# A change to a kernel

A Trainium2 kernel in raw Bass. Each change is traced through the code before it is run; then its result is given, and at the end why.

## The inputs

From the reference program:

~~~python
kernel_name = 'mk_seq_preln_d1_jaxref_r8_a25073'
_drawn_inputs = setup_inputs
def setup_inputs(seed: int=0):
    np.random.seed(seed)
    _w = jnp.asarray
    def _L0_attn_setup():
        import jax, jax.numpy as jnp
        import numpy as np
        N_HEADS = 16
        N_KV_HEADS = 4
        HEAD_DIM = 128
        D_MODEL = 256
        SINK = 4
        WINDOW = 32
        B, T = (2, 256)
        def _sink_window_mask(t: int) -> jnp.ndarray:
            pos = jnp.arange(t)
            q = pos[:, None]
            k = pos[None, :]
            return (k <= q) & ((k < SINK) | (k >= q - WINDOW + 1))
        def _masked_softmax(scores: jnp.ndarray, mask: jnp.ndarray) -> jnp.ndarray:
            floor = jnp.finfo(scores.dtype).min
            ms = jnp.where(mask, scores, floor)
            row_max = jnp.max(ms, axis=-1, keepdims=True)
            row_max = jnp.where(jnp.isfinite(row_max), row_max, jnp.zeros_like(row_max))
            ex = jnp.exp(ms - row_max) * mask.astype(scores.dtype)
            denom = jnp.maximum(jnp.sum(ex, axis=-1, keepdims=True), 1e-09)
            return ex / denom
        key = jax.random.key(seed)
        k0, k1, k2, k3, k4 = jax.random.split(key, 5)
        s = 1.0 / np.sqrt(D_MODEL)
        return {'x': jax.random.normal(k0, (B, T, D_MODEL), dtype=jnp.float32), 'wq': jax.random.normal(k1, (N_HEADS * HEAD_DIM, D_MODEL), dtype=jnp.float32) * s, 'wk': jax.random.normal(k2, (N_KV_HEADS * HEAD_DIM, D_MODEL), dtype=jnp.float32) * s, 'wv': jax.random.normal(k3, (N_KV_HEADS * HEAD_DIM, D_MODEL), dtype=jnp.float32) * s, 'wo': jax.random.normal(k4, (D_MODEL, N_HEADS * HEAD_DIM), dtype=jnp.float32) * s}
    _L0_attn_in = _L0_attn_setup()
    def _L0_ffn_setup():
        import jax, jax.numpy as jnp
        import numpy as np
        QMAX = 127.0
        QMIN = -128.0
        key = jax.random.key(seed)
        k1, k2, k3 = jax.random.split(key, 3)
        B, N, D, O = (4, 512, 256, 256)
        x = jax.random.normal(k1, (B, N, D), dtype=jnp.float32)
        weight = jax.random.normal(k2, (O, D), dtype=jnp.float32)
        bias = jax.random.normal(k3, (O,), dtype=jnp.float32)
        return {'x': x, 'weight': weight, 'bias': bias}
    _L0_ffn_in = _L0_ffn_setup()
    _d = {'L0_attn_x': _L0_attn_in['x'], 'L0_attn_wq': _L0_attn_in['wq'], 'L0_attn_wk': _L0_attn_in['wk'], 'L0_attn_wv': _L0_attn_in['wv'], 'L0_attn_wo': _L0_attn_in['wo'], 'L0_ffn_weight': _L0_ffn_in['weight'], 'L0_ffn_bias': _L0_ffn_in['bias']}
    _x0 = _d['L0_attn_x']
    _d['L0_attn_x'] = jax.random.normal(jax.random.fold_in(jax.random.key(seed), 1), (16, 256, 256), dtype=_x0.dtype)
    del _x0
    return _d
def setup_inputs(seed=0):
    import zlib
    import numpy as np
    out = dict(_drawn_inputs(seed))
    spreads = {}
    factors = {}
    for name, (base, spread) in spreads.items():
        noise = np.random.default_rng([zlib.crc32(name.encode()), seed]).standard_normal(out[name].shape)
        drawn = base * np.exp(spread * noise) if base else spread * noise
        out[name] = jnp.asarray(drawn.astype(out[name].dtype))
    for name, factor in factors.items():
        out[name] = (out[name] * factor).astype(out[name].dtype)
    return out
~~~

## The kernel

This version passes the check below. Parts that the changes do not touch are left out, as marked.

~~~python
from contextlib import ExitStack
import concourse.bass as bass
from concourse import mybir
F32 = mybir.dt.float32
F16 = mybir.dt.float16
BF16 = mybir.dt.bfloat16
I32 = mybir.dt.int32
ALU = mybir.AluOpType
ACT = mybir.ActivationFunctionType
AX = mybir.AxisListType
B, T, D = 16, 256, 256
H, KV, HD = 16, 4, 128
NT = 9
STEP, WIN, KEYS = 28, 32, 64
P_UP = 32768.0
MAGIC = 12582912.0
NU = B * KV
CHUNKS = [(0, 8), (8, 9)]
PAIRS = [(0, 0), (0, 1), (1, 0)]
BANK_Q = (0, 1)
BANK_S = (2, 3)
BANK_PT, BANK_KV = 2, 3
BANK_O = (4, 5)
BANK_F = 6
BANK_OUT = 7
KV_TILE = ((0, 0), (1, 0), (1, 1), (0, 1))
def q0_of(s):
    return 0 if s == 0 else STEP * s + 4
# ... lines 29 to 44 left out
WINDOW_COPIES = 2 * len(window_pieces()) + 2
def build(nc, x_d, wq_d, wk_d, wv_d, wo_d, wf_d, bias_d, mask_d, idh_d, idb_d, idf_d, out_d):
    with ExitStack() as ctx:
        def sb(name, shape, dt):
            return ctx.enter_context(nc.sbuf_tensor(name, shape, dt))
        def sem(name):
            return ctx.enter_context(nc.semaphore(name))
        X = sb("X", [128, 2 * B, D], F32)
        WqT = sb("WqT", [128, 2, 2, H * HD], F16)
        WkT = sb("WkT", [128, 2, 2, KV * HD], F16)
# ... lines 55 to 65 left out
        wo32 = pool16[:, :].bitcast(F32).rearrange("p (g n) -> p g n", g=KV)
# ... lines 67 to 94 left out
        VW = [VW0[:, :, :, :],
# ... lines 96 to 101 left out
        E = sb("E", [128, 2, NT, KEYS], F32)
        Pn = small[:, :, 0:NT * KEYS].rearrange("p u (s k) -> p u s k", k=KEYS)
        PP = sb("PP", [128, 2, NT, 2, KEYS], F16)
        PT = sb("PT", [128, 2, 1024], F16)
        OT = pool16[:, 0:4096].rearrange("p (u l h t) -> p u l h t", u=2, l=2, h=4)
# ... lines 107 to 116 left out
        ps = ctx.enter_context(nc.psum_tensor("ps", [128, 8, 512], F32))
        banks = [ps[:, i, :] for i in range(8)]
        def half(i, dt):
            return banks[i].bitcast(dt)
# ... lines 121 to 132 left out
        peak, w_h, ln_h = sem("peak"), sem("w_h"), sem("ln_h")
        k_h, v_h, q_h, expd = sem("k_h"), sem("v_h"), sem("q_h"), sem("expd")
        p_h, o_h = sem("p_h"), sem("o_h")
        cst_ok, ln_st, ln_xn, xt_ok = sem("cst_ok"), sem("ln_st"), sem("ln_xn"), sem("xt_ok")
        am_s = sem("am_s")
        w_s, w_l, w_mo, osc_ok, esc_ok = sem("w_s"), sem("w_l"), sem("w_mo"), sem("osc_ok"), sem("esc_ok")
        k_l, v_l, q_l = sem("k_l"), sem("v_l"), sem("q_l")
        s_m, s_mx, p_r = sem("s_m"), sem("s_mx"), sem("p_r")
# ... lines 141 to 143 left out
        f_t, f_y, f_z, wf_s, p_dve = sem("f_t"), sem("f_y"), sem("f_z"), sem("wf_s"), sem("p_dve")
        z_ok, ld_z = sem("z_ok"), sem("ld_z")
# ... lines 146 to 148 left out
        W_ORDER = ("k", "v", "q0", "q1", "q2", "q3", "o0", "o1", "o2", "o3")
        L_ORDER = ("k", "q0", "v", "q1", "q2", "q3", "o0", "o1", "o2", "o3")
        def w_at(name, j):
            return 2 * W_ORDER.index(name) + j + 1
        def l_at(name, j=1):
            return 2 * L_ORDER.index(name) + j + 1
        W_BANKS = {"k": (4, 5), "v": (6, 7), "q0": (0, 1), "q1": (4, 5), "q2": (4, 5), "q3": (4, 5),
                   "o0": (6, 1), "o1": (6, 1), "o2": (6, 1), "o3": (6, 1)}
        W_INTO = {"k": (WkT, 0, 4), "v": (WvT, 0, 5), "q0": (WqT, 0, 0), "q1": (WqT, 512, 1),
                  "q2": (WqT, 1024, 2), "q3": (WqT, 1536, 3)}
        def w_halves(name, j):
# ... lines 160 to 166 left out
        def w_bank(name, j):
            return banks[W_BANKS[name][j]][:, :].rearrange("p (k r) -> p k r", k=2)
        SETS = {"kv": (0, 4, 6, 2), "q0": (1, 0, 1, 3), "q": (2, 1, 4, 6), "o": (3, 6, 7, None)}
        def am_bank(name):
            return banks[BANK_OUT if name == "o" else BANK_S[0]]
# ... lines 172 to 179 left out
            dst = [bass.AP(Qs, ((p * 2 + l) * NT * 128) + 64 * f, [[4 * NT * 128, 128], [32, 2], [128, NT], [1, 32]])
                   for l in range(2)]
            return src, dst
        def k_views(b, f):
            src = bass.AP(ps, 512 * BANK_KV, [[4096, 128], [256, 2], [STEP, 8], [1, KEYS - 4]])
            snk = bass.AP(ps, 512 * BANK_KV, [[4096, 128], [256, 2], [0, 8], [1, 4]])
            return src, snk, [Kw[:, b % 2, 2 * f:2 * f + 2, l] for l in range(2)]
        def v_bank(b, t):
            return {(0, 0): 6, (0, 1): 7, (1, 1): 6}.get((b, t), BANK_KV)
        def o_view(j):
            return banks[BANK_O[j]][:, :].rearrange("p (h q) -> p h q", h=4), slice(128 * j, 128 * j + 128)
        def o_h_at(u, j):
            return 2 * (u - (u > NU - 3)) + j + 1
        def at(lag, t):
            return (t - lag) // KV if t >= lag and (t - lag) % KV == 0 and (t - lag) // KV < B else None
        block = ctx.enter_context(nc.Block())
# ... lines 196 to 249 left out
        def _(pe):
            def w_transpose(name, src, js=(0, 1)):
                for j in js:
                    for n in range(4):
                        if name[0] == "o":
                            piece = src[:, (n % 2) * 512 + (2 * j + n // 2) * 128:(n % 2) * 512 + (2 * j + n // 2) * 128 + 128]
                        else:
                            piece = src[:, (2 * j + n % 2) * D + (n // 2) * 128:(2 * j + n % 2) * D + (n // 2) * 128 + 128]
                        t = pe.transpose(banks[W_BANKS[name][j]][:, n * 128:n * 128 + 128], piece, idf[:, :])
                    t.then_inc(w_ps, 1)
# ... lines 260 to 268 left out
            def maxima_out(name):
                n, c0, c1, _ = SETS[name]
                m = c1 - c0
                pe.wait_ge(am_s, 2 * n + 2)
                pe.matmul(am_bank(name)[:, 128:128 + m], ones[0:m, :], dg[0:m, 0:m], start=True, stop=True).then_inc(am_ps, 1)
            def wo_transpose(g):
                pe.wait_ge(ld_o[g], 16)
                if g == 1:
                    pe.wait_ge(v_l, 4)
                elif g:
                    pe.wait_ge(w_l, l_at(f"o{g - 1}", 0))
                w_transpose(f"o{g}", wo32[:, g, :], (0,))
                pe.wait_ge(q_l, 2 * (g + 2) + 2)
                w_transpose(f"o{g}", wo32[:, g, :], (1,))
            def x_transpose(b):
                pe.wait_ge(ln_l, b + 1)
                if b == 1:
                    pe.wait_ge(v_l, 1)
                elif b == 2:
                    pe.wait_ge(w_l, l_at("o2", 0))
                elif b == 3:
                    pe.wait_ge(wf_s, 13)
                elif b > 3:
                    pe.wait_ge(f_y, 2 * (b - 3))
                i = BANK_KV if b == 0 else BANK_F
                v = half(i, F16).rearrange("p (k l t) -> p k l t", k=2, l=2)
                for k in range(2):
                    for l in range(2):
                        for t in range(2):
                            a = pe.transpose(v[:, k, l, t * 128:t * 128 + 128], xhl[:, t, l, k * 128:k * 128 + 128], idh[:, :])
                a.then_inc(xt_ps, 1)
            def k_fill(b, f):
                for j in range(2):
                    g = 2 * f + j
                    n = 0
                    for k in range(2):
                        for wl, xl in PAIRS:
                            n += 1
                            a = pe.matmul(banks[BANK_KV][:, j * 256:j * 256 + 256], WkT[:, k, wl, g * 128:g * 128 + 128],
                                          xT[:, b % 2, k, xl, :], start=(n == 1), stop=(n == 6))
                a.then_inc(k_ps, 1)
            def v_fill(b, t):
                n = 0
                for k in range(2):
                    for xl, wl in PAIRS:
                        n += 1
                        a = pe.matmul(banks[v_bank(b, t)][:, :], xT[:, b % 2, k, xl, t * 128:t * 128 + 128], WvT[:, k, wl, :],
                                      start=(n == 1), stop=(n == 6))
                a.then_inc(v_ps, 1)
            def q_fill(u, f):
                b, g = divmod(u, KV)
                if u:
                    pe.wait_ge(q_l, 2 * (u - 1) + f + 1)
                if b == 0:
                    pe.wait_ge(w_l, l_at(f"q{g}"))
                if f == 1 and 3 <= u <= 6:
                    pe.wait_ge(w_l, l_at(f"o{u - 3}"))
                if f == 0 and g == 0:
                    pe.wait_ge(xt_ok, b + 1)
                if f == 0 and u == 9:
                    pe.wait_ge(wf_s, 14)
                for j in range(2):
                    h = 4 * g + 2 * f + j
                    n = 0
                    for k in range(2):
                        for wl, xl in PAIRS:
                            n += 1
                            a = pe.matmul(banks[BANK_Q[f]][:, j * 256:j * 256 + 256], WqT[:, k, wl, h * 128:h * 128 + 128],
                                          xT[:, b % 2, k, xl, :], start=(n == 1), stop=(n == 6))
                a.then_inc(q_ps, 1)
            def scores(u):
                b, g = divmod(u, KV)
                p = u % 2
                pe.wait_ge(q_l, 2 * u + 2)
                if g in (0, 2):
                    pe.wait_ge(k_l, 2 * b + g // 2 + 1)
                for c, (s0, s1) in enumerate(CHUNKS):
                    if c == 0 and u == 0:
                        pe.wait_ge(w_s, S_Q)
                    elif c == 0 and u == NU - 1:
                        pe.wait_ge(s_m, u)
                    elif c == 0 and u > 1:
                        pe.wait_ge(pt_ok, u - 1)
                    if c == 1 and u == 0:
                        pe.wait_ge(k_l, 1)
                    if c == 1 and u > 0:
                        kv_free(u - 1)
                    for s in range(s0, s1):
                        w = max(s - 1, 0)
                        for n, (ql, kl) in enumerate(PAIRS):
                            a = pe.matmul(banks[BANK_S[c]][:, (s - s0) * KEYS:(s - s0 + 1) * KEYS],
                                          Qs[:, p, ql, s * 128:s * 128 + 128], Kw[:, b % 2, g, kl, w, :],
                                          start=(n == 0), stop=(n == 2))
                    a.then_inc(s_ps, 1)
            def kv_free(t):
                if t < 3:
                    pe.wait_ge((k_l, k_l, v_l)[t], (2, 3, 3)[t])
                elif t // KV + 1 < B:
                    kind, n = KV_TILE[t % KV]
                    pe.wait_ge(v_l if kind else k_l, 2 * (t // KV + 1) + n + 1)
                else:
                    pe.wait_ge(s_m, t + 1)
            def kv_fill(t):
                b, g = divmod(t, KV)
                pe.wait_ge(s_m, t + 1)
                if t == 0:
                    k_fill(0, 1)
                elif t == 1:
                    pe.wait_ge(xt_ok, 2)
                    k_fill(1, 0)
                elif t == 2:
                    v_fill(1, 0)
                    pe.wait_ge(w_l, l_at("o0", 0))
                    v_fill(1, 1)
                else:
                    if g == 0:
                        pe.wait_ge(xt_ok, b + 2)
                    kind, n = KV_TILE[g]
                    (v_fill if kind else k_fill)(b + 1, n)
            def p_transpose(u):
                p = u % 2
                pe.wait_ge(p_l, u + 1) if u < NU - 1 else pe.wait_ge(p_dve, 2)
                if u < NU - 2:
                    pe.wait_ge(s_m, u + 2 if u < NU - 3 else NU)
                else:
                    pe.wait_ge(pt_ok, u)
                v = half(BANK_PT, F16).rearrange("p (h q) -> p h q", h=4)
                for s in reversed(range(NT)):
                    a = pe.transpose(v[:, :, STEP * s:STEP * s + 32], PP[:, p, s].rearrange("p l k -> p (l k)"), idh[:, :])
                a.then_inc(pt_ps, 1)
            def pv(u, j):
                b, g = divmod(u, KV)
                if j == 0:
                    pe.wait_ge(pt_ok, u + 1)
                    if g == 0:
                        pe.wait_ge(vw[b % 2], 16 * WINDOW_COPIES * (b // 2 + 1))
                        if b == 0:
                            pe.wait_ge(z_ok, 1)
                        if b == 1:
                            pe.wait_ge(ld_z, 16)
                if u:
                    pe.wait_ge(o_l, 2 * u + j - 1)
                for s, c0, c1 in output_pieces(j):
                    w = max(s - 1, 0)
                    o = banks[BANK_O[j]][:, :].rearrange("p (h q) -> p h q", h=4)[:, :, c0 - 128 * j:c1 - 128 * j]
                    pt = PT[:, u % 2].rearrange("p (h q) -> p h q", h=4)[:, :, c0:c1]
                    pe.matmul(o, VW[b % 2][:, w, 0, g * 128:g * 128 + 128], pt, start=True, stop=False)
                    a = pe.matmul(o, VW[b % 2][:, w, 1, g * 128:g * 128 + 128], pt, start=False, stop=True)
                a.then_inc(o_ps, 1)
            def out_proj(u, h0=0, h1=4):
                b, g = divmod(u, KV)
                p = u % 2
                if h0 == 0:
                    pe.wait_ge(o_l, 2 * u + 2)
                    if b == 0:
                        pe.wait_ge(w_l, l_at(f"o{g}"))
                    if g == 0 and b:
                        pe.wait_ge(f_x2, b)
# ... lines 427 to 435 left out
                    a.then_inc(out_ps, 1)
            def ffn_t(b):
                pe.wait_ge(f_xq, b + 1)
                if b:
                    pe.wait_ge(f_y, 2 * b)
                v = half(BANK_F, BF16)[:, 0:512].rearrange("p (k t) -> p k t", k=2)
                for k in range(2):
                    for t in range(2):
                        a = pe.transpose(v[:, k, t * 128:t * 128 + 128], xq[:, t, k * 128:k * 128 + 128], idb[:, :])
                a.then_inc(ft_ps, 1)
            def ffn_mm(b):
                pe.wait_ge(f_t, b + 1)
                if b == 0:
                    pe.wait_ge(wf_s, 13)
                for t in range(2):
                    for k in range(2):
                        a = pe.matmul(banks[BANK_F][:, t * 256:t * 256 + 256], xqT[:, k, t * 128:t * 128 + 128],
                                      WfT[:, k, :], start=(k == 0), stop=(k == 1))
                a.then_inc(fm_ps, 1)
            def ffn_weights():
                v = half(BANK_F, BF16)[:, 0:512].rearrange("p (k o) -> p k o", k=2)
                pe.wait_ge(wf_s, 12)
                pe.wait_ge(ld_idb, 16)
                for k in range(2):
                    for t in range(2):
                        a = pe.transpose(v[:, k, t * 128:t * 128 + 128], wfi[:, t, k * 128:k * 128 + 128], idb[:, :])
                a.then_inc(wf_ps, 1)
                pe.wait_ge(q_l, 2 * 8 + 1)
                pe.matmul(banks[0][:, 0:256], ones[:, :], diag[:, :, :].rearrange("p t o -> p (t o)"),
                          start=True, stop=True).then_inc(wf_ps, 1)
            pe.wait_ge(ld_idf, 16)
# ... lines 467 to 486 left out
            w_transpose("q1", big[:, 1, :])
            pe.wait_ge(w_l, l_at("v"))
            v_fill(0, 0)
            v_fill(0, 1)
            for t in range(NU - 2):
                b, g = divmod(t, KV)
                back, more = t > 1, b + 1 < B
                last, mm = at(9, t), at(10, t)
                scores(t)
                if more and g == 0:
                    x_transpose(b + 1)
                if t == 1:
                    pe.wait_ge(v_l, 2)
                    columns_up("o")
                q_fill(t + 1, 0)
                if back:
                    pv(t - 2, 0)
                    pv(t - 2, 1)
                if mm is not None:
                    ffn_mm(mm)
                if t == 1:
                    maxima_out("o")
                q_fill(t + 1, 1)
                if t < 2:
                    pe.wait_ge(w_l, l_at(f"q{t + 1}"))
                    pe.wait_ge(ld_q[t + 2], 16)
                    w_transpose(f"q{t + 2}", big[:, t + 2, :])
                if t == 7:
                    ffn_weights()
                if more:
                    kv_fill(t)
                if last is not None:
                    ffn_t(last)
                if t > 0:
                    p_transpose(t - 1)
                if back:
                    if t == 2:
# ... lines 524 to 530 left out
            q_fill(u + 1, 1)
            pv(u - 2, 0)
            pv(u - 2, 1)
            ffn_mm(B - 3)
            scores(u + 1)
            p_transpose(u - 1)
            out_proj(u - 2)
            pv(u - 1, 0)
            pv(u - 1, 1)
            p_transpose(u)
            out_proj(u - 1, 0, 2)
# ... lines 542 to 554 left out
        def _(act):
            def weight_sum(n, dst, src, loaded):
                act.wait_ge(loaded, 16)
                if n:
                    act.wait_ge(peak, n)
                act.activation(mag[:, :], src, ACT.Abs, accum_out=dst).then_inc(peak, 1)
            def w_high(name):
                for j in range(2):
                    hi, _, c = w_halves(name, j)
                    act.wait_ge(w_ps, w_at(name, j))
                    act.wait_ge(w_s, {4: S_KV, 5: S_KV, 0: S_Q0, 6: S_O}.get(c, S_Q))
                    act.activation(hi, w_bank(name, j), ACT.Copy, scale=up[:, c:c + 1]).then_inc(w_h, 1)
            def ln_split(b):
                act.wait_ge(ln_xn, 2 * b + 2)
                if b:
                    act.wait_ge(xt_ps, b)
                act.activation(xhl[:, :, 0, :], xn[:, :, :], ACT.Copy).then_inc(ln_h, 1)
            def k_high(b, f):
                src, snk, dst = k_views(b, f)
                act.wait_ge(k_ps, 2 * b + f + 1)
                act.activation(dst[0][:, :, :, 4:KEYS], src, ACT.Copy)
                act.activation(dst[0][:, :, :, 0:4], snk, ACT.Copy).then_inc(k_h, 1)
            def v_high(b, t):
# ... lines 578 to 580 left out
                act.activation(Vn[:, t, 0, :], banks[v_bank(b, t)][:, :], ACT.Copy).then_inc(v_h, 1)
            def q_high(u, f):
                src, dst = q_views(u % 2, f)
                act.wait_ge(q_ps, 2 * u + f + 1)
                act.activation(dst[0], src, ACT.Copy).then_inc(q_h, 1)
            def exps(u):
                p = u % 2
                act.wait_ge(s_d, u + 1)
                if u == 0:
                    act.wait_ge(esc_ok, 1)
                act.activation(E[:, p], Sm[:, p], ACT.Exp, scale=esc[:, u % KV:u % KV + 1]).then_inc(expd, 1)
            def x_evac(b):
                act.wait_ge(xt_ps, b + 1)
                act.activation(xT[:, b % 2].rearrange("p k l t -> p (k l t)"),
                               half(BANK_KV if b == 0 else BANK_F, F16), ACT.Copy).then_inc(xt_ok, 1)
            def pt_evac(u):
                act.wait_ge(pt_ps, u + 1)
                act.activation(PT[:, u % 2], half(BANK_PT, F16), ACT.Copy).then_inc(pt_ok, 1)
            def ffn_t_evac(b):
                act.wait_ge(ft_ps, b + 1)
                if b:
                    act.wait_ge(fm_ps, b)
                act.activation(xqT[:, :, :], half(BANK_F, BF16)[:, 0:512].rearrange("p (k t) -> p k t", k=2),
                               ACT.Copy).then_inc(f_t, 1)
            def p_high(u):
                p = u % 2
                if u < NU - 1:
                    act.wait_ge(p_n, u + 1)
                else:
                    act.wait_ge(p_dve, 1)
                if u > 1:
                    act.wait_ge(pt_ps, u - 1)
                act.activation(PP[:, p, :, 0, :], Pn[:, p], ACT.Copy).then_inc(p_h, 1)
            def o_high(u, j):
                src, cols = o_view(j)
                act.wait_ge(o_ps, 2 * u + j + 1)
                if j == 0 and u > 1:
                    act.wait_ge(out_ps, u - 1)
                act.activation(OT[:, u % 2, 0, :, cols], src, ACT.Copy, scale=1.0 / P_UP).then_inc(o_h, 1)
# ... lines 620 to 638 left out
            for t in range(NU - 2):
                b, g = divmod(t, KV)
                before, back, more, last = t > 0, t > 1, b + 1 < B, at(9, t)
                if more and g == 0:
                    x_evac(b + 1)
                q_high(t + 1, 0)
                if back:
                    o_high(t - 2, 0)
                    o_high(t - 2, 1)
                if before:
                    p_high(t - 1)
                exps(t)
                q_high(t + 1, 1)
                if t == 0:
                    w_high("q2")
                if t == 1:
                    w_high("q3")
                if t == 2 or (g == 1 and t > 1 and b + 2 < B):
                    ln_split(b + 2)
                if t == 0:
                    k_high(0, 1)
                elif t == 1:
# ... lines 661 to 664 left out
                elif more:
                    kind, n = KV_TILE[g]
                    (v_high if kind else k_high)(b + 1, n)
                if last is not None:
                    ffn_t_evac(last)
                if before:
                    pt_evac(t - 1)
                if t == 0:
                    for n in range(1, KV):
                        weight_sum(6 + n, amo[:, n:n + 1], wo32[:, n, :], ld_o[n])
                if 1 <= t <= 4:
# ... lines 676 to 696 left out
        def _(dve):
            def ln_stats(b):
                p = b % 2
                dve.wait_ge(ld_x[b], 16)
                for t in range(2):
                    dve.bn_stats(st[:, p, t, :], X[:, 2 * b + t, :]).then_inc(ln_st, 1)
                    dve.wait_ge(ln_st, 4 * b + 2 * t + 1)
                    dve.bn_aggr(mv[:, p, t, :], st[:, p, t, :]).then_inc(ln_st, 1)
# ... lines 705 to 712 left out
            def k_low(b, f):
                src, snk, dst = k_views(b, f)
                dve.wait_ge(k_h, 2 * b + f + 1)
                dve.tensor_tensor(dst[1][:, :, :, 4:KEYS], src, dst[0][:, :, :, 4:KEYS], ALU.subtract)
                dve.tensor_tensor(dst[1][:, :, :, 0:4], snk, dst[0][:, :, :, 0:4], ALU.subtract).then_inc(k_l, 1)
            def v_low(b, t):
                dve.wait_ge(v_h, 2 * b + t + 1)
                dve.tensor_tensor(Vn[:, t, 1, :], banks[v_bank(b, t)][:, :], Vn[:, t, 0, :], ALU.subtract).then_inc(v_l, 1)
            def q_low(u, f):
                src, dst = q_views(u % 2, f)
                dve.wait_ge(q_h, 2 * u + f + 1)
                dve.tensor_tensor(dst[1], src, dst[0], ALU.subtract).then_inc(q_l, 1)
# ... lines 725 to 733 left out
            def probs(u):
                p = u % 2
                dve.wait_ge(expd, u + 1)
                dve.tensor_reduce(sm[:, p, :], E[:, p], AX.X, ALU.add).then_inc(p_r, 1)
                dve.wait_ge(p_r, 3 * u + 1)
                dve.tensor_scalar(sg[:, p, :], sm[:, p, :], 1e-9, 1.0 / P_UP, ALU.max, ALU.mult).then_inc(p_r, 1)
                dve.wait_ge(p_r, 3 * u + 2)
                dve.reciprocal(rr[:, p, :], sg[:, p, :]).then_inc(p_r, 1)
            def o_high(u, j):
                src, cols = o_view(j)
                dve.wait_ge(o_ps, 2 * u + j + 1)
                if j == 0:
                    dve.wait_ge(out_ps, u - 1)
                dve.tensor_scalar(OT[:, u % 2, 0, :, cols], src, 1.0 / P_UP, None, ALU.mult).then_inc(o_h2, 1)
            def o_low(u, j):
                src, cols = o_view(j)
                if u == NU - 3:
                    dve.wait_ge(o_h2, j + 1)
                else:
                    dve.wait_ge(o_h, o_h_at(u, j))
                dve.scalar_tensor_tensor(OT[:, u % 2, 1, :, cols], src, 1.0 / P_UP, OT[:, u % 2, 0, :, cols],
                                         ALU.mult, ALU.subtract).then_inc(o_l, 1)
            def ffn_residual(b):
                x2 = X[:, 2 * b:2 * b + 2, :]
                dve.wait_ge(out_ps, KV * b + 4)
                if b == 0:
                    dve.wait_ge(osc_ok, 1)
                dve.scalar_tensor_tensor(x2, banks[BANK_OUT][:, :].rearrange("p (t d) -> p t d", t=2), osc[:, 0:1],
                                         x2, ALU.mult, ALU.add).then_inc(f_x2, 1)
            def ffn_stats(b):
                dve.wait_ge(f_x2, b + 1)
                for t in range(2):
                    dve.bn_stats(st2[:, t, :], X[:, 2 * b + t, :]).then_inc(f_st, 1)
                    dve.wait_ge(f_st, 4 * b + 2 * t + 1)
                    dve.bn_aggr(mv2[:, t, :], st2[:, t, :]).then_inc(f_st, 1)
# ... lines 769 to 787 left out
            def ffn_out(b):
                dve.wait_ge(fm_ps, b + 1)
                if b:
                    dve.wait_ge(f_o, 2 * b - 1)
                for t in range(2):
                    dve.scalar_tensor_tensor(y[:, t, :], banks[BANK_F][:, t * 256:t * 256 + 256], fx[:, 2 + t:3 + t],
                                             wsrow[:, :], ALU.mult, ALU.mult).then_inc(f_y, 1)
                    if b == B - 1:
                        dve.wait_ge(f_y, 2 * b + t + 1)
                        dve.wait_ge(f_xb, 1)
                        dve.tensor_tensor(yo[:, b % 2, t, :], yo[:, b % 2, t, :], y[:, t, :], ALU.add).then_inc(f_z, 1)
            def maxima(name):
                n, c0, c1, _ = SETS[name]
                m = c1 - c0
                dve.wait_ge(am_ps, 2 * n + 1)
                dve.tensor_reduce(top[0:m, :], am_bank(name)[0:m, 0:128], AX.X, ALU.max).then_inc(am_s, 1)
                dve.wait_ge(am_s, 2 * n + 1)
                dve.tensor_scalar(dg[0:m, 0:m], idf[0:m, 0:m], top[0:m, 0:1], None, ALU.mult).then_inc(am_s, 1)
# ... lines 806 to 817 left out
            def w_low(name):
                for j in range(2):
                    hi, lo, c = w_halves(name, j)
                    dve.wait_ge(w_h, w_at(name, j))
                    dve.scalar_tensor_tensor(lo, w_bank(name, j), up[:, c:c + 1], hi, ALU.mult, ALU.subtract).then_inc(w_l, 1)
# ... lines 823 to 847 left out
            def ffn_weights():
                dve.wait_ge(wf_ps, 1)
                dve.tensor_copy(WfT[:, :, :], half(BANK_F, BF16)[:, 0:512].rearrange("p (k o) -> p k o", k=2)).then_inc(wf_s, 1)
                dve.wait_ge(wf_ps, 2)
                dve.tensor_copy(wsrow[:, :], banks[0][:, 0:256]).then_inc(wf_s, 1)
# ... lines 853 to 876 left out
            for t in range(NU - 2):
# ... lines 878 to 885 left out
                    dve.wait_ge(peak, 10)
                    dve.tensor_reduce(am[:, 6:7], amo[:, :], AX.X, ALU.max).then_inc(w_mo, 1)
                    maxima("o")
                q_low(t + 1, 0)
                if t == 1:
                    scales("o")
                    dve.wait_ge(w_s, S_O)
                    dve.tensor_tensor(osc[:, :], dn[:, 5:6], dn[:, 6:7], ALU.mult).then_inc(osc_ok, 1)
                if done is not None:
                    ffn_residual(done)
                if back:
                    o_low(t - 2, 0)
                    o_low(t - 2, 1)
                probs(t)
                q_low(t + 1, 1)
                if t == 0:
                    w_low("q2")
                if t == 1:
                    w_low("q3")
                if done is not None:
                    ffn_stats(done)
                if norm is not None:
                    ffn_norm(norm)
# ... lines 909 to 911 left out
                    ln_stats(b + 2)
                if t == 2 or (g == 1 and t > 1 and b + 2 < B):
                    ln_norm(b + 2)
                if mm is not None:
                    ffn_out(mm)
                if t == 5:
                    ffn_weight_scale()
                if t == 6:
                    ffn_weight_round()
                if t == 7:
                    ffn_weights()
                if t == 0:
                    k_low(0, 1)
                elif t == 1:
                    k_low(1, 0)
                elif t == 2:
                    v_low(1, 0)
                    v_low(1, 1)
                elif more:
                    kind, n = KV_TILE[g]
                    (v_low if kind else k_low)(b + 1, n)
                if 1 <= t <= 4:
                    w_low(f"o{t - 1}")
            u = NU - 2
# ... lines 936 to 939 left out
                o_low(u - 2, j)
            probs(u)
            q_low(u + 1, 1)
            ffn_out(B - 3)
            ffn_stats(B - 2)
            s_max(u + 1)
            for j in range(2):
                o_high(u - 1, j)
                o_low(u - 1, j)
            probs(u + 1)
            p = (u + 1) % 2
            dve.wait_ge(p_r, 3 * NU)
            dve.wait_ge(p_l, NU - 2)
            dve.tensor_tensor(Pn[:, p], E[:, p], rr[:, p, :].unsqueeze(2).to_broadcast([128, NT, KEYS]),
                              ALU.mult).then_inc(p_dve, 1)
            dve.wait_ge(p_h, NU)
            dve.tensor_tensor(PP[:, p, :, 1, :], Pn[:, p], PP[:, p, :, 0, :], ALU.subtract).then_inc(p_dve, 1)
            ffn_norm(B - 2)
# ... lines 958 to 969 left out
        def _(pool):
            def ln_rstd(b):
                p = b % 2
                pool.wait_ge(ln_st, 4 * b + 4)
                pool.tensor_tensor(rs[:, p, :, 1], mv[:, p, :, 1], cst[:, 0:2], ALU.add).then_inc(ln_rs, 1)
                pool.wait_ge(ln_rs, 2 * b + 1)
                pool.tensor_tensor(rs[:, p, :, 0], rs[:, p, :, 1], cst[:, 2:4], ALU.pow).then_inc(ln_rs, 1)
            def ln_low(b):
                pool.wait_ge(ln_h, b + 1)
                pool.tensor_tensor(xhl[:, :, 1, :], xn[:, :, :], xhl[:, :, 0, :], ALU.subtract).then_inc(ln_l, 1)
            def f_rstd(b):
                pool.wait_ge(f_st, 4 * b + 4)
                pool.tensor_tensor(rs2[:, :, 1], mv2[:, :, 1], cst[:, 0:2], ALU.add).then_inc(f_rs, 1)
                pool.wait_ge(f_rs, 2 * b + 1)
                pool.tensor_tensor(rs2[:, :, 0], rs2[:, :, 1], cst[:, 2:4], ALU.pow).then_inc(f_rs, 1)
            def s_shift(u):
                p = u % 2
                pool.wait_ge(s_mx, u + 1)
                pool.tensor_tensor(Sm[:, p], Sm[:, p], mx[:, p, :].unsqueeze(2).to_broadcast([128, NT, KEYS]),
                                   ALU.subtract).then_inc(s_d, 1)
            def p_norm(u):
                p = u % 2
                pool.wait_ge(p_r, 3 * u + 3)
                if u > 1:
                    pool.wait_ge(p_l, u - 1)
                pool.tensor_tensor(Pn[:, p], E[:, p], rr[:, p, :].unsqueeze(2).to_broadcast([128, NT, KEYS]),
                                   ALU.mult).then_inc(p_n, 1)
            def p_low(u):
                p = u % 2
                pool.wait_ge(p_h, u + 1)
                pool.tensor_tensor(PP[:, p, :, 1, :], Pn[:, p], PP[:, p, :, 0, :], ALU.subtract).then_inc(p_l, 1)
# ... lines 1001 to 1005 left out
            def ffn_store(b):
                pool.wait_ge(f_y, 2 * b + 2)
                add_bias(b, y[:, :, :]).then_inc(f_o, 1)
                pool.wait_ge(f_o, 2 * b + 1)
                pool.tensor_tensor(yo[:, b % 2], yo[:, b % 2], X[:, 2 * b:2 * b + 2, :], ALU.add).then_inc(f_o, 1)
# ... lines 1011 to 1015 left out
            for t in range(NU - 2):
                b, g = divmod(t, KV)
                done, kept = at(6, t), at(11, t)
                if t:
                    p_norm(t - 1)
                s_shift(t)
                if t:
                    p_low(t - 1)
                if kept is not None:
                    ffn_store(kept)
                if t == 3 or (g == 2 and t > 2 and b + 2 < B):
                    ln_low(b + 2)
                if done is not None:
                    f_rstd(done)
                if g == 0 and b + 2 < B:
                    ln_rstd(b + 2)
            p_norm(NU - 3)
            s_shift(NU - 2)
            p_low(NU - 3)
            ffn_store(B - 3)
            f_rstd(B - 2)
            s_shift(NU - 1)
# ... lines 1038 to 1054 left out
_INS = ["L0_attn_x", "L0_attn_wq", "L0_attn_wk", "L0_attn_wv", "L0_attn_wo", "L0_ffn_weight", "L0_ffn_bias"]
def kernel(**inputs):
# ... lines 1057 to 1066 left out
    for name, a, dt in given:
        arrays[f"in_{name}"] = a
        args.append(nc.dram_tensor(f"in_{name}", a.shape, dt, kind="ExternalInput").ap())
    args.append(nc.dram_tensor("out_0", (B, T, D), F32, kind="ExternalOutput").ap())
# ... lines 1071 to 1074 left out
~~~

## The check

Each version is built for the chip and then run in the instruction-level simulator with its race detector on. The run must end, and the outputs must be finite and agree with the reference within bounds. A version can fail by a data race, a semaphore race, a deadlock, NaN or inf, wrong values, a read of memory that it has not written, or a refusal by the build. The simulator fills memory that was never written with NaN and refuses most reads of bytes that still belong to an earlier tile.

## Change 1, to the kernel above

~~~diff
--- before.py
+++ after.py
@@ -19,9 +19,10 @@
 PAIRS = [(0, 0), (0, 1), (1, 0)]
 BANK_Q = (0, 1)
 BANK_S = (2, 3)
-BANK_PT, BANK_KV = 2, 3
+BANK_PT = 2
+BANK_F = 3
 BANK_O = (4, 5)
-BANK_F = 6
+BANK_KV = 6
 BANK_OUT = 7
 KV_TILE = ((0, 0), (1, 0), (1, 1), (0, 1))
 def q0_of(s):
@@ -153,7 +154,7 @@
         def l_at(name, j=1):
             return 2 * L_ORDER.index(name) + j + 1
         W_BANKS = {"k": (4, 5), "v": (6, 7), "q0": (0, 1), "q1": (4, 5), "q2": (4, 5), "q3": (4, 5),
-                   "o0": (6, 1), "o1": (6, 1), "o2": (6, 1), "o3": (6, 1)}
+                   "o0": (0, 1), "o1": (0, 1), "o2": (0, 1), "o3": (0, 1)}
         W_INTO = {"k": (WkT, 0, 4), "v": (WvT, 0, 5), "q0": (WqT, 0, 0), "q1": (WqT, 512, 1),
                   "q2": (WqT, 1024, 2), "q3": (WqT, 1536, 3)}
         def w_halves(name, j):
@@ -180,12 +181,14 @@
             dst = [bass.AP(Qs, ((p * 2 + l) * NT * 128) + 64 * f, [[4 * NT * 128, 128], [32, 2], [128, NT], [1, 32]])
                    for l in range(2)]
             return src, dst
+        def k_bank(b, f):
+            return BANK_F if (b, f) == (0, 0) else BANK_KV
         def k_views(b, f):
-            src = bass.AP(ps, 512 * BANK_KV, [[4096, 128], [256, 2], [STEP, 8], [1, KEYS - 4]])
-            snk = bass.AP(ps, 512 * BANK_KV, [[4096, 128], [256, 2], [0, 8], [1, 4]])
+            src = bass.AP(ps, 512 * k_bank(b, f), [[4096, 128], [256, 2], [STEP, 8], [1, KEYS - 4]])
+            snk = bass.AP(ps, 512 * k_bank(b, f), [[4096, 128], [256, 2], [0, 8], [1, 4]])
             return src, snk, [Kw[:, b % 2, 2 * f:2 * f + 2, l] for l in range(2)]
         def v_bank(b, t):
-            return {(0, 0): 6, (0, 1): 7, (1, 1): 6}.get((b, t), BANK_KV)
+            return {(0, 1): BANK_OUT, (1, 1): BANK_F}.get((b, t), BANK_KV)
         def o_view(j):
             return banks[BANK_O[j]][:, :].rearrange("p (h q) -> p h q", h=4), slice(128 * j, 128 * j + 128)
         def o_h_at(u, j):
@@ -273,25 +276,13 @@
                 pe.matmul(am_bank(name)[:, 128:128 + m], ones[0:m, :], dg[0:m, 0:m], start=True, stop=True).then_inc(am_ps, 1)
             def wo_transpose(g):
                 pe.wait_ge(ld_o[g], 16)
-                if g == 1:
-                    pe.wait_ge(v_l, 4)
-                elif g:
-                    pe.wait_ge(w_l, l_at(f"o{g - 1}", 0))
-                w_transpose(f"o{g}", wo32[:, g, :], (0,))
                 pe.wait_ge(q_l, 2 * (g + 2) + 2)
-                w_transpose(f"o{g}", wo32[:, g, :], (1,))
+                w_transpose(f"o{g}", wo32[:, g, :])
             def x_transpose(b):
                 pe.wait_ge(ln_l, b + 1)
-                if b == 1:
-                    pe.wait_ge(v_l, 1)
-                elif b == 2:
-                    pe.wait_ge(w_l, l_at("o2", 0))
-                elif b == 3:
-                    pe.wait_ge(wf_s, 13)
-                elif b > 3:
-                    pe.wait_ge(f_y, 2 * (b - 3))
-                i = BANK_KV if b == 0 else BANK_F
-                v = half(i, F16).rearrange("p (k l t) -> p k l t", k=2, l=2)
+                if b:
+                    pe.wait_ge(s_m, 1 if b == 1 else 4 * (b - 1))
+                v = half(BANK_F, F16).rearrange("p (k l t) -> p k l t", k=2, l=2)
                 for k in range(2):
                     for l in range(2):
                         for t in range(2):
@@ -304,7 +295,7 @@
                     for k in range(2):
                         for wl, xl in PAIRS:
                             n += 1
-                            a = pe.matmul(banks[BANK_KV][:, j * 256:j * 256 + 256], WkT[:, k, wl, g * 128:g * 128 + 128],
+                            a = pe.matmul(banks[k_bank(b, f)][:, j * 256:j * 256 + 256], WkT[:, k, wl, g * 128:g * 128 + 128],
                                           xT[:, b % 2, k, xl, :], start=(n == 1), stop=(n == 6))
                 a.then_inc(k_ps, 1)
             def v_fill(b, t):
@@ -321,11 +312,11 @@
                     pe.wait_ge(q_l, 2 * (u - 1) + f + 1)
                 if b == 0:
                     pe.wait_ge(w_l, l_at(f"q{g}"))
-                if f == 1 and 3 <= u <= 6:
+                if f == 0 and 3 <= u <= 6:
                     pe.wait_ge(w_l, l_at(f"o{u - 3}"))
                 if f == 0 and g == 0:
                     pe.wait_ge(xt_ok, b + 1)
-                if f == 0 and u == 9:
+                if f == 0 and u == 10:
                     pe.wait_ge(wf_s, 14)
                 for j in range(2):
                     h = 4 * g + 2 * f + j
@@ -345,14 +336,14 @@
                 for c, (s0, s1) in enumerate(CHUNKS):
                     if c == 0 and u == 0:
                         pe.wait_ge(w_s, S_Q)
-                    elif c == 0 and u == NU - 1:
+                    elif u == NU - 1:
                         pe.wait_ge(s_m, u)
                     elif c == 0 and u > 1:
                         pe.wait_ge(pt_ok, u - 1)
                     if c == 1 and u == 0:
                         pe.wait_ge(k_l, 1)
                     if c == 1 and u > 0:
-                        kv_free(u - 1)
+                        f_free(u - 1)
                     for s in range(s0, s1):
                         w = max(s - 1, 0)
                         for n, (ql, kl) in enumerate(PAIRS):
@@ -360,29 +351,38 @@
                                           Qs[:, p, ql, s * 128:s * 128 + 128], Kw[:, b % 2, g, kl, w, :],
                                           start=(n == 0), stop=(n == 2))
                     a.then_inc(s_ps, 1)
-            def kv_free(t):
-                if t < 3:
-                    pe.wait_ge((k_l, k_l, v_l)[t], (2, 3, 3)[t])
-                elif t // KV + 1 < B:
-                    kind, n = KV_TILE[t % KV]
-                    pe.wait_ge(v_l if kind else k_l, 2 * (t // KV + 1) + n + 1)
-                else:
-                    pe.wait_ge(s_m, t + 1)
+            def f_free(t):
+                b, g = divmod(t, KV)
+                if t == 0:
+                    pe.wait_ge(xt_ok, 2)
+                elif t == 2:
+                    pe.wait_ge(v_l, 4)
+                elif t == 8:
+                    pe.wait_ge(wf_s, 13)
+                elif g == 3 and b + 2 < B:
+                    pe.wait_ge(xt_ok, b + 3)
+                elif at(9, t) is not None:
+                    pe.wait_ge(f_t, at(9, t) + 1)
+                elif at(10, t) is not None and t < NU - 2:
+                    pe.wait_ge(f_y, 2 * at(10, t) + 2)
             def kv_fill(t):
                 b, g = divmod(t, KV)
-                pe.wait_ge(s_m, t + 1)
                 if t == 0:
+                    pe.wait_ge(v_l, 1)
                     k_fill(0, 1)
                 elif t == 1:
                     pe.wait_ge(xt_ok, 2)
+                    pe.wait_ge(k_l, 2)
                     k_fill(1, 0)
                 elif t == 2:
+                    pe.wait_ge(k_l, 3)
                     v_fill(1, 0)
-                    pe.wait_ge(w_l, l_at("o0", 0))
+                    pe.wait_ge(s_m, t + 1)
                     v_fill(1, 1)
                 else:
                     if g == 0:
                         pe.wait_ge(xt_ok, b + 2)
+                    pe.wait_ge(k_l if g < 2 else v_l, 2 * b + (2, 3, 3, 4)[g])
                     kind, n = KV_TILE[g]
                     (v_fill if kind else k_fill)(b + 1, n)
             def p_transpose(u):
@@ -436,8 +436,10 @@
                     a.then_inc(out_ps, 1)
             def ffn_t(b):
                 pe.wait_ge(f_xq, b + 1)
-                if b:
+                if b == B - 1:
                     pe.wait_ge(f_y, 2 * b)
+                else:
+                    pe.wait_ge(s_m, min(4 * b + 10, NU))
                 v = half(BANK_F, BF16)[:, 0:512].rearrange("p (k t) -> p k t", k=2)
                 for k in range(2):
                     for t in range(2):
@@ -446,7 +448,9 @@
             def ffn_mm(b):
                 pe.wait_ge(f_t, b + 1)
                 if b == 0:
-                    pe.wait_ge(wf_s, 13)
+                    pe.wait_ge(wf_s, 14)
+                if b < B - 2:
+                    pe.wait_ge(s_m, min(4 * b + 11, NU))
                 for t in range(2):
                     for k in range(2):
                         a = pe.matmul(banks[BANK_F][:, t * 256:t * 256 + 256], xqT[:, k, t * 128:t * 128 + 128],
@@ -456,11 +460,12 @@
                 v = half(BANK_F, BF16)[:, 0:512].rearrange("p (k o) -> p k o", k=2)
                 pe.wait_ge(wf_s, 12)
                 pe.wait_ge(ld_idb, 16)
+                pe.wait_ge(s_m, 9)
                 for k in range(2):
                     for t in range(2):
                         a = pe.transpose(v[:, k, t * 128:t * 128 + 128], wfi[:, t, k * 128:k * 128 + 128], idb[:, :])
                 a.then_inc(wf_ps, 1)
-                pe.wait_ge(q_l, 2 * 8 + 1)
+                pe.wait_ge(q_l, 2 * 9 + 1)
                 pe.matmul(banks[0][:, 0:256], ones[:, :], diag[:, :, :].rearrange("p t o -> p (t o)"),
                           start=True, stop=True).then_inc(wf_ps, 1)
             pe.wait_ge(ld_idf, 16)
@@ -493,17 +498,13 @@
                 back, more = t > 1, b + 1 < B
                 last, mm = at(9, t), at(10, t)
                 scores(t)
-                if more and g == 0:
-                    x_transpose(b + 1)
+                if back:
+                    pv(t - 2, 0)
+                    pv(t - 2, 1)
                 if t == 1:
                     pe.wait_ge(v_l, 2)
                     columns_up("o")
                 q_fill(t + 1, 0)
-                if back:
-                    pv(t - 2, 0)
-                    pv(t - 2, 1)
-                if mm is not None:
-                    ffn_mm(mm)
                 if t == 1:
                     maxima_out("o")
                 q_fill(t + 1, 1)
@@ -511,12 +512,18 @@
                     pe.wait_ge(w_l, l_at(f"q{t + 1}"))
                     pe.wait_ge(ld_q[t + 2], 16)
                     w_transpose(f"q{t + 2}", big[:, t + 2, :])
-                if t == 7:
-                    ffn_weights()
                 if more:
                     kv_fill(t)
+                if t == 0:
+                    x_transpose(1)
+                elif g == 3 and b + 2 < B:
+                    x_transpose(b + 2)
+                if t == 8:
+                    ffn_weights()
                 if last is not None:
                     ffn_t(last)
+                if mm is not None:
+                    ffn_mm(mm)
                 if t > 0:
                     p_transpose(t - 1)
                 if back:
@@ -531,10 +538,10 @@
             q_fill(u + 1, 1)
             pv(u - 2, 0)
             pv(u - 2, 1)
-            ffn_mm(B - 3)
             scores(u + 1)
             p_transpose(u - 1)
             out_proj(u - 2)
+            ffn_mm(B - 3)
             pv(u - 1, 0)
             pv(u - 1, 1)
             p_transpose(u)
@@ -592,7 +599,7 @@
             def x_evac(b):
                 act.wait_ge(xt_ps, b + 1)
                 act.activation(xT[:, b % 2].rearrange("p k l t -> p (k l t)"),
-                               half(BANK_KV if b == 0 else BANK_F, F16), ACT.Copy).then_inc(xt_ok, 1)
+                               half(BANK_F, F16), ACT.Copy).then_inc(xt_ok, 1)
             def pt_evac(u):
                 act.wait_ge(pt_ps, u + 1)
                 act.activation(PT[:, u % 2], half(BANK_PT, F16), ACT.Copy).then_inc(pt_ok, 1)
@@ -639,22 +646,18 @@
             for t in range(NU - 2):
                 b, g = divmod(t, KV)
                 before, back, more, last = t > 0, t > 1, b + 1 < B, at(9, t)
-                if more and g == 0:
-                    x_evac(b + 1)
-                q_high(t + 1, 0)
+                if before:
+                    p_high(t - 1)
                 if back:
                     o_high(t - 2, 0)
                     o_high(t - 2, 1)
-                if before:
-                    p_high(t - 1)
+                q_high(t + 1, 0)
                 exps(t)
                 q_high(t + 1, 1)
                 if t == 0:
                     w_high("q2")
                 if t == 1:
                     w_high("q3")
-                if t == 2 or (g == 1 and t > 1 and b + 2 < B):
-                    ln_split(b + 2)
                 if t == 0:
                     k_high(0, 1)
                 elif t == 1:
@@ -665,10 +668,16 @@
                 elif more:
                     kind, n = KV_TILE[g]
                     (v_high if kind else k_high)(b + 1, n)
+                if t == 0:
+                    x_evac(1)
+                elif g == 3 and b + 2 < B:
+                    x_evac(b + 2)
                 if last is not None:
                     ffn_t_evac(last)
                 if before:
                     pt_evac(t - 1)
+                if t == 2 or (g == 1 and t > 1 and b + 2 < B):
+                    ln_split(b + 2)
                 if t == 0:
                     for n in range(1, KV):
                         weight_sum(6 + n, amo[:, n:n + 1], wo32[:, n, :], ld_o[n])
@@ -886,22 +895,36 @@
                     dve.wait_ge(peak, 10)
                     dve.tensor_reduce(am[:, 6:7], amo[:, :], AX.X, ALU.max).then_inc(w_mo, 1)
                     maxima("o")
+                if done is not None:
+                    ffn_residual(done)
+                if back:
+                    o_low(t - 2, 0)
+                    o_low(t - 2, 1)
                 q_low(t + 1, 0)
                 if t == 1:
                     scales("o")
                     dve.wait_ge(w_s, S_O)
                     dve.tensor_tensor(osc[:, :], dn[:, 5:6], dn[:, 6:7], ALU.mult).then_inc(osc_ok, 1)
-                if done is not None:
-                    ffn_residual(done)
-                if back:
-                    o_low(t - 2, 0)
-                    o_low(t - 2, 1)
                 probs(t)
                 q_low(t + 1, 1)
                 if t == 0:
                     w_low("q2")
                 if t == 1:
                     w_low("q3")
+                if t == 0:
+                    k_low(0, 1)
+                elif t == 1:
+                    k_low(1, 0)
+                elif t == 2:
+                    v_low(1, 0)
+                    v_low(1, 1)
+                elif more:
+                    kind, n = KV_TILE[g]
+                    (v_low if kind else k_low)(b + 1, n)
+                if mm is not None:
+                    ffn_out(mm)
+                if t == 8:
+                    ffn_weights()
                 if done is not None:
                     ffn_stats(done)
                 if norm is not None:
@@ -912,24 +935,10 @@
                     ln_stats(b + 2)
                 if t == 2 or (g == 1 and t > 1 and b + 2 < B):
                     ln_norm(b + 2)
-                if mm is not None:
-                    ffn_out(mm)
                 if t == 5:
                     ffn_weight_scale()
                 if t == 6:
                     ffn_weight_round()
-                if t == 7:
-                    ffn_weights()
-                if t == 0:
-                    k_low(0, 1)
-                elif t == 1:
-                    k_low(1, 0)
-                elif t == 2:
-                    v_low(1, 0)
-                    v_low(1, 1)
-                elif more:
-                    kind, n = KV_TILE[g]
-                    (v_low if kind else k_low)(b + 1, n)
                 if 1 <= t <= 4:
                     w_low(f"o{t - 1}")
             u = NU - 2
@@ -940,12 +949,12 @@
                 o_low(u - 2, j)
             probs(u)
             q_low(u + 1, 1)
-            ffn_out(B - 3)
             ffn_stats(B - 2)
             s_max(u + 1)
             for j in range(2):
                 o_high(u - 1, j)
                 o_low(u - 1, j)
+            ffn_out(B - 3)
             probs(u + 1)
             p = (u + 1) % 2
             dve.wait_ge(p_r, 3 * NU)
@@ -1017,21 +1026,19 @@
                 b, g = divmod(t, KV)
                 done, kept = at(6, t), at(11, t)
                 if t:
-                    p_norm(t - 1)
+                    p_low(t - 1)
                 s_shift(t)
-                if t:
-                    p_low(t - 1)
                 if kept is not None:
                     ffn_store(kept)
                 if t == 3 or (g == 2 and t > 2 and b + 2 < B):
                     ln_low(b + 2)
+                p_norm(t)
                 if done is not None:
                     f_rstd(done)
                 if g == 0 and b + 2 < B:
                     ln_rstd(b + 2)
-            p_norm(NU - 3)
+            p_low(NU - 3)
             s_shift(NU - 2)
-            p_low(NU - 3)
             ffn_store(B - 3)
             f_rstd(B - 2)
             s_shift(NU - 1)
~~~

### Trace

1. Hunks in order.
- Constants: `BANK_F` 6→3, `BANK_KV` 3→6. `W_BANKS` for o0..o3 goes from (6, 1) to (0, 1).
- `k_bank` is new: batch 0, half 0 stays in bank 3. `v_bank(1,1)` becomes bank 3.
- `wo_transpose`: one wait on `q_l`, both halves together.
- `x_transpose`: waits on `s_m`, always bank 3.
- `q_fill`: the `w_l` wait for o-weights moves to f == 0, and the `wf_s` wait to u == 10.
- `scores`/`f_free`/`kv_fill`: new guards for banks 3 and 6.
- `ffn_t`, `ffn_mm`, `ffn_weights`: new `s_m`, `f_y`, `wf_s`, `q_l` waits.
- PE loop: `pv(t - 2, ·)` now precedes `q_fill(t + 1, 0)`. `x_transpose` moves to t = 0 or g == 3, `ffn_weights` to t = 8, `ffn_mm` later.
- ACT, DVE and Pool loops are reordered to match (`p_high`, `o_high`, `ln_split`, `x_evac`, `o_low`, `k_low`, `ffn_out`, `p_norm`).

2. Bank 6 as the KV bank. Is each fill preceded by the previous fill's last read? At t = 0, `wait_ge(v_l, 1)` covers V(0,0). At t = 1, `k_l` 2 covers K(0,1). At t = 2, `k_l` 3 covers K(1,0). At t = 3, `v_l` 4 is beyond the 3 needed. A middle trip, t = 8..11 with b = 2, gives k_l 6, k_l 7, v_l 7, v_l 8: K(2,1), K(3,0), V(3,0), V(3,1) read. Each matches, and the low-half read follows the high-half read through `k_h`/`v_h`. Bank 6 closes.

3. Bank 3, shared by score chunk 1 and the F work. At t = 0, `x_transpose(1)` waits `s_m` 1, and `scores(1)` chunk 1 waits `xt_ok` 2. At t = 2, `v_fill(1, 1)` waits `s_m` 3 and `scores(3)` waits `v_l` 4. At t = 3, `x_transpose(2)` waits `s_m` 4 and `scores(4)` waits `xt_ok` 3. At t = 8, `ffn_weights` waits `s_m` 9 and `scores(9)` waits `wf_s` 13. At t = 9, `ffn_t(0)` waits `s_m` 10 and `scores(10)` waits `f_t` 1. At t = 10, `ffn_mm(0)` waits `s_m` 11 and `scores(11)` waits `f_y` 2. These counts agree with the readers.

4. `xT` reuse. `x_evac(2)` at t = 3 overwrites `xT[:, 0]`. The last batch-0 readers are `q_fill(3, ·)` at t = 2 and the earlier K/V fills; all precede `x_transpose(2)` on PE. The Trainium skill's TensorE page says that matmuls complete in program order, so `xt_ps` 3 covers them.

5. Banks 0 and 1 for o-weights. `wo_transpose(g)` waits `q_l` 2(g+2)+2: for g = 0 that is 6, both halves of q(2) read. `q_fill(3, 0)` waits for `l_at("o0")` at j = 1, so o0 is fully read from both banks before reuse. The call site of `wo_transpose` is left out; its ACT and DVE partners run at t = 1..4 at the end of the trip. `diag` into bank 0 waits `q_l` 19 and `q_fill(10, 0)` waits `wf_s` 14; both fit t = 8 and t = 9.

6. Pool and ACT order. Does `p_norm(t)` at the end of trip t deadlock? It needs `p_r` 3t+3 from `probs(t)`, which needs `exps(t)`, which needs `s_shift(t)`, earlier on Pool. `p_high(t - 1)` needs `p_n` t from the previous Pool trip. `ln_low(2)` at t = 3 needs `ln_h` 3 from the end of ACT trip 2. `ffn_store(0)` at t = 11 needs `f_y` 2 from DVE trip 10. No cycle appears.

7. Banks 4 and 5, where `pv` moved. Before the first `pv` these banks hold weight transposes: `"q3": (4, 5)`. At t = 1 PE runs `w_transpose("q3", ...)`. ACT reads both in `w_high("q3")`, and DVE reads both in `w_low("q3")`:
`dve.scalar_tensor_tensor(lo, w_bank(name, j), up[:, c:c + 1], hi, ...).then_inc(w_l, 1)`.
At t = 2 PE runs `scores(2)` and now at once `pv(0, 0)`, which writes `banks[BANK_O[0]]`, bank 4, then `pv(0, 1)` bank 5. Does any wait place `w_low("q3")` before those writes?

8. Formerly `q_fill(3, 0)` stood in front of `pv(0, 0)`, and for u = 3 its `pe.wait_ge(w_l, l_at("q3"))` = 2·5+1+1 = 12 covered both reads. Now it comes after both `pv` calls. The waits of `pv(0, 0)` are `pt_ok` 1, `vw[0]` and `z_ok`; `if u:` skips `o_l`. `scores(2)` adds `q_l` 6, `k_l` 2 and `pt_ok` 1, and `f_free(1)` takes no branch (g = 1, `at(9, 1)` and `at(10, 1)` are None).

9. Do these imply the DVE read indirectly? `q_l` 6 comes from `q_low(2, 1)`, immediately before `w_low("q3")` in trip 1, so it proves nothing about it. `k_l` 2 is from trip 0. `pt_ok` 1 comes from ACT's `pt_evac(0)`, after `w_high("q3")`, which covers ACT's read only. Its chain back is `pt_ps` 1, `p_l` 1, `p_h` 1, `p_n` 1, `p_r` 3, that is, `probs(0)` in DVE trip 0, with `s_m` 2 before `q_low`. `k_high(1, 0)` on ACT needs only PE. `wo_transpose(0)` waits `q_l` 6 again.

10. `vw[0]` counts window copies of V of batch 0. `v_windows` and the `z_ok` producer are left out. Their data need is `v_l` 2, and PE waits for `v_l` 2 at t = 1 before `columns_up("o")`, whose result DVE needs in `maxima("o")`, ahead of `w_low("q3")`. Nothing printed makes the copies depend on a later DVE instruction.

11. So bank 4 or 5 can be written by PE while DVE still reads q3's transpose. The PSUM page of the Trainium skill states that two engines on one bank and quadrant at once collide and are not arbitrated. If the write lands first, q3's low half is also wrong. The q2 transpose has no such gap: its `w_l` wait stands before `w_transpose("q3")` at t = 1.

12. Other moves: `o_low` ahead of `q_low` needs only `o_h`; `ffn_residual(0)` at t = 6 needs `out_ps` 4 from the end of trip 5. `OT` over `wo32` group 0 is written only after `o_ps` 1, later on PE than `wo_transpose(0)` if that runs in trip 1. New operands are plain PSUM banks with PE, ACT and DVE users, all legal.

13. Weighing: bank 3, bank 6 and banks 0/1 close by count. The moved `pv(0, ·)` lost the `w_l` 12 wait that ordered it after `w_low("q3")`, and no printed chain replaces it. A race detector working on ordering should report it whether or not timing exposes it. The residual doubt is a left-out wait behind `vw[0]` or `z_ok`. The forecast is a data race on bank 4 or 5.

Verdict before the run: it fails with a data race (chance of passing: 17 in 100).

### Result

The version failed with a data race.

~~~text
PsumBankConflict: PSUM bank conflict (core 0): PE WRITE(ps) and the earlier DVE READ(ps) both use PSUM bank 4, partitions 0-31, and nothing orders them: the earlier instruction is DVE instruction #80 and engine PE is only synchronized with DVE instructions through #79.
Prior Instruction I-10634 : DVE TensorScalarPtr wait:S[w_h]>=11 out=[dt.float16@WqT_set+3584:[[8192, 128], [4096, 2], [1, 256]]] in=[dt.float32@ps_set+2048:[[4096, 128], [1, 512]], dt.float32@up_set+3:[[7, 128], [1, 1]], dt.float16@WqT_set+1536:[[8192, 128], [4096, 2], [1, 256]]] op0=AluOpType.mult reverse0=False op1=AluOpType.subtract reverse1=False apply_transpose=False is_tensor_scalar_addr=False is_scalar_tensor_tensor=True is_tensor_tensor_scan=False negate_second_output=False  update:S[w_l]++1
Current Instruction I-853 :  PE Matmult wait:S[z_ok]>=1 out=[dt.float32@ps_set+2048:[[4096, 128], [128, 4], [1, 32]]] in=[dt.float16@PT_set:[[2048, 128], [256, 4], [1, 32]], dt.float16@VW0_set:[[8192, 128], [1, 128]]] start_tensor_calc=True stop_tensor_calc=False tile_size=(128, 128) tile_position=(0, 0) 
~~~

## Trying a fix

Steps 7 and 8 found this fault. DVE #80, waiting `w_h` 11, is `w_low("q3")` for j = 0, reading bank 4; the matmul waiting `z_ok` 1 is `pv(0, 0)`. Synchronization reaches only #79. Waiting there for `l_at("q3")` = 12 covers bank 5 too.

~~~diff
--- before.py
+++ after.py
@@ -405,4 +405,5 @@
                         if b == 0:
                             pe.wait_ge(z_ok, 1)
+                            pe.wait_ge(w_l, l_at("q3"))
                         if b == 1:
                             pe.wait_ge(ld_z, 16)
~~~

The new `w_l` 12 wait puts both DVE reads before `pv(0, 0)` and, in PE order, `pv(0, 1)`. It closes no cycle: `w_low("q3")` belongs to trip 1 and needs only the q3 transpose and ACT's copy. The remaining risk is a later fault, chiefly in the tail: Pool's `ffn_store(B - 3)` now depends on a later `ffn_out(B - 3)` ahead of `s_shift(NU - 1)`, and ACT's tail is left out. A pass is likelier than not. Chance of passing: 77 in 100.

The patched version passed the check.

The run confirms that `w_l` 12 orders both q3 reads before `pv(0, ·)`; it shows no later fault, so the feared tail deadlock did not appear, though the patched version was not run on a chip. It cures the fault and keeps the moved `pv`. It gives up one overlap: the bank 4 write also waits for the bank 5 read, where 11 would do if `pv(0, 1)` had its own wait for 12. No other printed place needs mending.

## Why change 1 failed

The rule is in the message: two engines on one bank and the same partitions must be ordered. The Trainium skill's PSUM page says that such accesses are not arbitrated. Before the change, PE queue order behind the wait of `q_fill(3, 0)` protected banks 4 and 5. A chip is exposed too: a collision error with wrong data, or a read of overwritten weights. Whether its timing hits the window is not run.

The trace in hindsight. The forecast was right, by the real cause: steps 7, 8 and 9 decided the case, and they hold. Step 10 rested partly on left-out code (`v_windows` and the `z_ok` producer). Synchronization only through #79, at the matmul that waits on `z_ok`, settles that doubt about `vw[0]` and `z_ok`. Step 5 left the call site of `wo_transpose` open, and step 12 spoke only for the case that it runs in trip 1. The patched version's pass agrees with the counts for banks 0, 1, 3 and 6.

To carry over. When an instruction is moved ahead of another block on its queue, list the waits in that block and check whether one also released the memory that the instruction uses from an earlier user on another engine. The first trips need their own check, since setup code may be that user. Check that a remaining wait, directly or through a chain, can pass only after the last such use.
